# Two-layer graph attention followed by a routed mixture of experts

A Trainium2 kernel in raw Bass, and a series of changes to it. Each change is traced through the code, then its result is given.

Attention runs over G graphs, two layers each, with heads taken in pairs through an eight-slot `ring` (NC = 4, RING = 8, HP = 4, R = 32). For each slot Pool forms the negated scores, Vector applies the slope, the mask and a minimum, Scalar takes the exponential, Vector the reciprocal, and Pool scales. PE then transposes the slot, Scalar evacuates it, and PE mixes it with the head's features. The second stage ranks the gate scores, gathers token rows, runs shared and routed experts as three matmuls over high and low f32r parts, and adds the weighted rows into `out`. Each engine has its own stream, and absolute semaphore counts such as `R * L + RING * j + s + 1` order the streams against each other.

## The inputs

The reference program's inputs, by name, type and shape:

~~~text
x: float32 [4, 512, 512]
ctx_512: float32 [4, 512, 128]
L0_xattn_W0: float32 [8, 128, 64]
L0_xattn_a_self0: float32 [8, 64]
L0_xattn_a_neigh0: float32 [8, 64]
L0_xattn_b0: float32 [8, 64]
L0_xattn_W1: float32 [8, 512, 64]
L0_xattn_a_self1: float32 [8, 64]
L0_xattn_a_neigh1: float32 [8, 64]
L0_xattn_b1: float32 [8, 64]
L0_ffn_gate_w: float32 [16, 512]
L0_ffn_expert_up_w: float32 [16, 704, 512]
L0_ffn_expert_down_w: float32 [16, 512, 352]
L0_ffn_shared_up_w: float32 [1408, 512]
L0_ffn_shared_down_w: float32 [512, 704]
~~~

## The kernel

This version passes the check below. Parts that the changes do not touch are left out, as marked.

~~~python
import concourse.bass as bass
from concourse import mybir
from contextlib import ExitStack
def gat_then_experts(nc, x, ctxT, W0, as0, an0, b0, W1, as1, an1, b1, gateT, experts, out):
    f32 = mybir.dt.float32
    ALU = mybir.AluOpType
    ACT = mybir.ActivationFunctionType
    AX = mybir.AxisListType
    i32 = mybir.dt.int32
    f32r = mybir.dt.float32r
    G, N, D = x.shape
    P = 128
    NC = N // P
    H, F_IN, O = W0.shape
    KC = D // P
    TT = G * NC
    R = H * NC
    SLOPE = 0.2
    MASK = 1e10
    EPS = 1e-5
    RING = 2 * NC
    HP = H // 2
    AHEAD_X = 6
    AHEAD_E = 4
    FREE = 2
    T = G * N
    E = gateT.shape[1]
    NGR, TOPG, TOPK = 4, 2, 4
    EG = E // NGR
    U = experts.shape[0]
    SH = U - E
    WL = experts.shape[2]
    DC = 3
    I = (WL - DC * D) // (2 * KC)
    LASTD = I - (DC - 1) * P
    SS = SH * TT
    RS = T * TOPK // P + E - 1
    PADS = P
    UP = KC * 2 * I
    PIECES = ((0, UP // 2), (UP // 2, UP), (UP, WL))
    NP_ = len(PIECES)
    x_v = x.rearrange("g (c p) d -> p (g c) d", p=P)
    ctx = ExitStack()
    with ctx:
        def sb(name, shape, dt=f32):
            return ctx.enter_context(nc.sbuf_tensor(name, shape, dt))
        def pb(name, shape, dt=f32):
            return ctx.enter_context(nc.psum_tensor(name, shape, dt))
        def sem(name):
            return ctx.enter_context(nc.semaphore(name))
# ... lines 51 to 53 left out
        with nc.sbuf_tensor("attention", [P, 4 * WL], f32) as attention:
            pass
        split = ctx.enter_context(nc.sbuf_tensor("split", [P, 4 * WL], f32r))
        w_stage = sb("w_stage", [P, 2 * WL])
        at = [0]
        def shared_space(cols):
            at[0] += cols
            return attention[:, at[0] - cols:at[0]]
# ... lines 62 to 86 left out
        t_rows = nc.dram_tensor("t_rows", [H, N], f32, kind="Internal").ap()
# ... lines 88 to 147 left out
        xn_rows = nc.dram_tensor("xn_rows", [T + PADS, D], f32, kind="Internal").ap()
        BEFORE_COUNTS = TT // 2 - 1 - TT // 4
# ... lines 150 to 152 left out
        def hidden_ps(a, b):
            return f_ps[:, 0, a * P:b * P].rearrange("p (c q) -> p c q", q=P)
# ... lines 155 to 191 left out
        MC = 7
# ... lines 193 to 230 left out
        def _(sp):
# ... lines 232 to 245 left out
            with sp.Fori(0, G) as g:
                sp.wait_ge(feat_done, 2 * g + FREE)
                sp.dma_start(ctx_sb[:], ctxT[bass.ds(g, 1), :, :].rearrange("a f n -> f (a n)")).then_inc(ctx_in, 16)
                for l in range(2):
                    L = 2 * g + l
# ... lines 251 to 267 left out
            for i in range(2):
                sp.wait_ge(xn_out[i], 16 * (TT // 2 + 1))
            sp.wait_ge(turned, TT + FREE)
            def load_tile(t, i):
                sp.dma_start(xg[:, i, :], xn_rows[bass.ds(t * P, P), :]).then_inc(tile_in[i], 16)
            def load_expert(e, i, n):
                sp.wait_ge(raw_in, 16 * n)
                sp.sem_inc(sp_waited, 1)
                sp.wait_ge(lo_ready, NP_ * (n - 1))
                sp.dma_start(w_stage[:, i * WL:(i + 1) * WL],
                             experts[bass.ds(e, 1), :, :].rearrange("a p w -> p (a w)")).then_inc(raw_in, 16)
# ... lines 279 to 282 left out
            def store_tile(t, i):
                sp.wait_ge(y_ready, t + 1)
                sp.dma_start(out[bass.ds(t * P, P), :], y_sb[:, i, :]).then_inc(tile_out[i], 16)
            with sp.Fori(0, TT // 2 - 1) as j:
                for i in range(2):
                    sp.wait_ge(turned, TT + 2 * j + i + 1 + FREE)
                    load_tile(2 * j + i + 2, i)
                    store_tile(2 * j + i, i)
# ... lines 291 to 296 left out
        def _(pool):
# ... lines 298 to 323 left out
            def sum_step(L, j, s):
                h, c = 2 * j + s // NC, s % NC
                i, slot = (s // NC) % 2, s % RING
                if c == 0:
                    pool.wait_ge(t_in[i], 16 * (HP * L + j + s // RING + 1))
                    pool.wait_ge(scol_ready, H * L + h + 1)
                pool.wait_ge(T_done, R * L + RING * j + s + 1)
                pool.sem_inc(pool_waited, 1)
                nc.gpsimd.tensor_scalar(ring[:, slot, :], t_sb[:, i, :], scol[:, i, c:c + 1], 1.0,
                                        ALU.add, ALU.mult).then_inc(x_ready, 1)
            def head_pair(L, j, last):
                for s in range(RING):
                    if not (last and s + AHEAD_X >= RING):
                        sum_step(L, j, s + AHEAD_X)
                    if s % 2 == 0:
                        pool.wait_ge(rec_ready, R // 2 * L + HP * j + s // 2 + 1)
                        pool.sem_inc(pool_waited, 1)
                    nc.gpsimd.tensor_scalar(ring[:, s, :], ring[:, s, :], rec[:, s:s + 1], 1.0,
                                            ALU.mult, ALU.mult).then_inc(alpha_ready, 1)
            with pool.Fori(0, G) as g:
                for l in range(2):
                    L = 2 * g + l
# ... lines 346 to 351 left out
            for u in range(SH):
                for n, (a, b) in enumerate(PIECES):
                    pool.wait_ge(hi_ready, NP_ * u + n + 1)
                    hi, lo = 2 * u * WL, (2 * u + 1) * WL
                    nc.gpsimd.tensor_tensor(split[:, lo + a:lo + b], w_stage[:, u * WL + a:u * WL + b],
                                            split[:, hi + a:hi + b].bitcast(f32), ALU.subtract).then_inc(lo_ready, 1)
            def shared_gate(s):
                pool.wait_ge(silu_done, s + 1)
                nc.gpsimd.tensor_tensor(hid[:], sg[:], up_sb, ALU.mult).then_inc(hid_ready, 1)
            def shared_x_low(t, i):
                pool.wait_ge(xT_ready, TT + t + 1)
                nc.gpsimd.tensor_tensor(xT_lo[:, i, :, :], xT_sb, xT_hi[:, i, :, :].bitcast(f32), ALU.subtract).then_inc(xT_split, 1)
            def shared_hidden_low(s):
                pool.wait_ge(hidT_ready, s + 1)
                nc.gpsimd.tensor_tensor(hidT_lo[:, 0:DC - 1, :], hidT[:, 0:DC - 1, :], hidT_hi[:, 0:DC - 1, :].bitcast(f32), ALU.subtract)
                nc.gpsimd.tensor_tensor(hidT_lo[0:LASTD, DC - 1, :], hidT[0:LASTD, DC - 1, :],
                                        hidT_hi[0:LASTD, DC - 1, :].bitcast(f32), ALU.subtract).then_inc(hidT_split, 1)
            def shared_add(t, i, nth):
                pool.wait_ge(sum_copied, t + 1)
                pool.wait_ge(tile_out[i], 16 * nth + 16)
                pool.sem_inc(pool_waited, 1)
                nc.gpsimd.tensor_tensor(y_sb[:, i, :], sum_sb[:], x_sb[:, bass.ds(t, 1), :].rearrange("p a d -> p (a d)"),
                                        ALU.add).then_inc(y_ready, 1)
            def shared_tile(t, i, nth, first=False):
                shared_gate(2 * t)
                shared_hidden_low(2 * t)
                if not first:
                    shared_add(t - 1, 1 - i, nth)
                shared_gate(2 * t + 1)
                shared_x_low(t + 1, 1 - i)
                shared_hidden_low(2 * t + 1)
            def gather(r, i, copies):
                pool.wait_ge(turned, 2 * TT + r - 1 + FREE)
                nc.gpsimd.tensor_copy(gidx[:, i:i + 1], idx_tab[:, bass.ds(r, 1)]).then_inc(idx_copied, 1)
                pool.wait_ge(idx_copied, copies)
                pool.sem_inc(pool_waited, 1)
                nc.gpsimd.indirect_dma_start(xg[:, i, :], None, xn_rows, bass.IndirectOffsetOnAxis(ap=gidx[:, i:i + 1], axis=0),
                                             bounds_check=T + PADS - 1, oob_is_err=True).then_inc(xg_in[i], 16)
            def scatter(r, i, copies, first=False):
                nc.gpsimd.tensor_copy(sidx[:, i:i + 1], idx_tab[:, bass.ds(r, 1)]).then_inc(idx_copied, 1)
                if not first:
                    pool.wait_ge(added, 16 * r)
                pool.wait_ge(idx_copied, copies)
                pool.wait_ge(y_ready, TT + r + 1)
                pool.sem_inc(pool_waited, 1)
                nc.gpsimd.indirect_dma_start(out, bass.IndirectOffsetOnAxis(ap=sidx[:, i:i + 1], axis=0), y_sb[:, i, :], None,
                                             bounds_check=T + PADS - 1, oob_is_err=True, compute_op=ALU.add).then_inc(added, 16)
            shared_x_low(0, 0)
            shared_tile(0, 0, 0, first=True)
# ... lines 401 to 430 left out
        def _(act):
# ... lines 432 to 434 left out
            def exp_step(L, r, slot):
                act.wait_ge(e_ready, R * L + r + 1)
                nc.scalar.activation(ring[:, slot, :], ring[:, slot, :], ACT.Exp, bias=mx[:, slot:slot + 1], scale=-1.0,
                                     accum_out=rsum[:, slot:slot + 1]).then_inc(p_ready, 1)
            def elu_parts_step(L, l, j, i):
                half = slice(O * i, O * i + O)
                act.wait_ge(mixed, H * L + 2 * j + i + 1)
                if i == 0:
                    act.wait_ge(hT_ready, HP * L + j + 1)
                nc.scalar.activation(pos[half, :], o_ps[half, i, :], ACT.Relu, bias=b_col[half, l, bass.ds(j, 1)])
                nc.scalar.activation(neg[half, :], o_ps[half, i, :], ACT.Relu, scale=-1.0,
                                     bias=b_neg[half, l, bass.ds(j, 1)]).then_inc(parts_ready, 1)
                if i == 1:
                    act.wait_ge(parts_ready, H * L + 2 * j + 2 + FREE)
                    nc.scalar.activation(neg[:], neg[:], ACT.Exp, scale=-1.0).then_inc(elu_parts, 1)
            def head_pair(L, l, j, first, last):
                for s in range(RING):
                    r = RING * j + s
                    act.wait_ge(T_done, R * L + r + 1 + RING)
                    c = s % NC
                    nc.scalar.activation(eT[:, s // NC, :, c * P:(c + 1) * P], tr_ps[:, s % 2, :, :], ACT.Copy).then_inc(evac_done, 1)
                    if c == 0 and not first:
                        elu_parts_step(L, l, j - 1, s // NC)
                    if not (last and s + AHEAD_E >= RING):
                        exp_step(L, r + AHEAD_E, (s + AHEAD_E) % RING)
            with act.Fori(0, G) as g:
                for l in range(2):
                    L = 2 * g + l
# ... lines 463 to 472 left out
            def copy_turned(n, i):
                act.wait_ge(turned, n + 1 + FREE)
                nc.scalar.activation(xT[i], tr_ps[:, i, :, :], ACT.Copy).then_inc(xT_ready, 1)
            for u in range(SH):
                act.wait_ge(raw_in, 16 * (u + 1))
                for a, b in PIECES:
                    nc.scalar.activation(split[:, 2 * u * WL + a:2 * u * WL + b], w_stage[:, u * WL + a:u * WL + b], ACT.Copy).then_inc(hi_ready, 1)
                with act.Fori(0, TT // 4) as j:
                    for i in range(2):
                        copy_turned(u * (TT // 2) + 2 * j + i, i)
            act.wait_ge(shift_done, 1)
            nc.scalar.activation(score[:], score[:], ACT.Exp).then_inc(exp_done, 1)
            def split_high(i, p):
                a, b = PIECES[p]
                nc.scalar.activation(split[:, bass.ds(i * 2 * WL + a, b - a)], w_stage[:, bass.ds(i * WL + a, b - a)], ACT.Copy).then_inc(hi_ready, 1)
            def silu(s):
                act.wait_ge(up_done, s + 1)
                nc.scalar.activation(sg[:], o_ps[:, 0, 0:I], ACT.Silu).then_inc(silu_done, 1)
            def x_high(n, i):
                act.wait_ge(turned, TT + n + 1 + FREE)
                nc.scalar.activation(xT_hi[:, i, :, :], tr_ps[:, i, :, :], ACT.Copy).then_inc(xT_ready, 1)
            def hidden_high(s):
                act.wait_ge(hid_turned, s + 1)
                nc.scalar.activation(hidT_hi[:, 0:DC - 1, :], hidden_ps(0, DC - 1), ACT.Copy)
                nc.scalar.activation(hidT_hi[0:LASTD, DC - 1, :], f_ps[0:LASTD, 0, (DC - 1) * P:DC * P], ACT.Copy).then_inc(hidT_ready, 1)
            def shared_silu(s):
                act.wait_ge(up_done, s + 1)
                nc.scalar.activation(sg[:], o_ps[:, 0, 0:I], ACT.Silu)
                nc.scalar.activation(up_sb, o_ps[:, 1, 0:I], ACT.Copy).then_inc(silu_done, 1)
            def shared_x(t, i):
                act.wait_ge(turned, TT + t + 1 + FREE)
                nc.scalar.activation(xT_sb, tr_ps[:, i, :, :], ACT.Copy)
                nc.scalar.activation(xT_hi[:, i, :, :], tr_ps[:, i, :, :], ACT.Copy).then_inc(xT_ready, 1)
            def shared_hidden(s):
                act.wait_ge(hid_turned, s + 1)
                for out_, in_ in ((hidT, hidden_ps), (hidT_hi, hidden_ps)):
                    nc.scalar.activation(out_[:, 0:DC - 1, :], in_(0, DC - 1), ACT.Copy)
                    last = nc.scalar.activation(out_[0:LASTD, DC - 1, :], in_(DC - 1, DC)[0:LASTD].rearrange("p c q -> p (c q)"), ACT.Copy)
                last.then_inc(hidT_ready, 1)
            def shared_sum(t, first=False):
                act.wait_ge(down_done, SH * (t + 1))
                if not first:
                    act.wait_ge(y_ready, t)
                nc.scalar.activation(sum_sb[:], f_ps[:, 2, :], ACT.Copy).then_inc(sum_copied, 1)
            def shared_tile(t, i, first=False):
                shared_silu(2 * t)
                shared_hidden(2 * t)
                if not isinstance(t, int) or t > 0:
                    shared_sum(t - 1, first)
                shared_silu(2 * t + 1)
                shared_x(t + 1, 1 - i)
                shared_hidden(2 * t + 1)
            shared_x(0, 0)
            shared_tile(0, 0)
            shared_tile(1, 1, first=True)
            shared_tile(2, 0)
            with act.Fori(1, TT // 2 - 1) as j:
                shared_tile(2 * j + 1, 1)
                shared_tile(2 * j + 2, 0)
            shared_silu(SS - 2)
            shared_hidden(SS - 2)
            act.wait_ge(raw_in, 16 * (SH + 1))
            split_high(0, 0)
            shared_sum(TT - 2)
            shared_silu(SS - 1)
            split_high(0, 1)
            x_high(TT, 0)
            shared_hidden(SS - 1)
            act.wait_ge(down_done, SS - 1)
            split_high(0, 2)
            def slot(r, i, last=False):
                if last:
                    silu(SS + r)
                    hidden_high(SS + r)
                    return
                new = act.value_load(ctl[0:1, 2, bass.ds(r, 1)], min_val=0, max_val=1)
                with act.If(new):
                    expert = act.value_load(ctl[0:1, 0, bass.ds(r, 1)], min_val=0, max_val=E - 1)
                    half = expert % 2
                    silu(SS + r)
                    act.wait_ge(raw_in, 16 * (SH + expert + 2))
                    x_high(TT + r + 1, 1 - i)
                    split_high(1 - half, 0)
                    hidden_high(SS + r)
                    split_high(1 - half, 1)
                    act.wait_ge(down_done, SS + r)
                    split_high(1 - half, 2)
                with act.Else():
                    silu(SS + r)
                    x_high(TT + r + 1, 1 - i)
                    hidden_high(SS + r)
            with act.Fori(0, (RS - 1) // 2) as j:
                slot(2 * j, 0)
                slot(2 * j + 1, 1)
            slot(RS - 1, 0, last=True)
        @block.vector
        def _(dve):
            made = [0]
            def then(ins):
                made[0] += 1
                ins.then_inc(setup_dve, 1)
                dve.wait_ge(setup_dve, made[0])
            dve.wait_ge(w_in, 16 * (1 + KC + 6))
            for l, w in ((0, w0_sb), (1, w1_sb)):
                for k in range(w.shape[1]):
                    for n in range(2):
                        then(nc.vector.tensor_tensor(prod[:], w[:, k, :, :].rearrange("p h o -> p (h o)"),
                                                     att_bc[:, 2 * l + n, :], ALU.mult))
                        then(nc.vector.tensor_reduce(out=wa[:, l + k, n * H:(n + 1) * H],
                                                     in_=prod[:].rearrange("p (h o) -> p h o", h=H),
                                                     op=ALU.add, axis=AX.X, negate=True))
            nc.vector.tensor_scalar(b_neg[:], b_col[:], -1.0, None, ALU.mult).then_inc(wa_ready, 1)
            for t in range(TT):
                if t % NC == 0:
# ... lines 587 to 591 left out
            then(last)
            nc.vector.tensor_scalar(rstd[:], mv[:, :, 1], EPS, None, ALU.add).then_inc(var_done, 1)
            dve.wait_ge(std_done, 1)
            then(nc.vector.reciprocal(rstd[:], rstd[:]))
            def score_step(L, j, k):
                s = 2 * k
                dve.wait_ge(x_ready, R * L + RING * j + s + 2)
                nc.vector.scalar_tensor_tensor(ring[:, s:s + 2, :], ring[:, s:s + 2, :], SLOPE,
                                               ring[:, s:s + 2, :], ALU.mult, ALU.min).then_inc(z_ready, 1)
                dve.wait_ge(z_ready, R // 2 * L + HP * j + k + 1)
                dve.sem_inc(dve_waited, 1)
                for m in range(2):
                    nc.vector.tensor_tensor_reduce(
                        out=ring[:, s + m, :], in0=ring[:, s + m, :], in1=nmask[:, (s + m) % NC, :],
                        scale=1.0, scalar=3.0e38, op0=ALU.add, op1=ALU.min,
                        accum_out=mx[:, s + m:s + m + 1]).then_inc(e_ready, 1)
            def reciprocal_step(L, j, k):
                s = (2 * k) % RING
                dve.wait_ge(p_ready, R * L + RING * j + 2 * k + 2)
                nc.vector.reciprocal(rec[:, s:s + 2], rsum[:, s:s + 2]).then_inc(rec_ready, 1)
            def column_step(h, i):
                nc.vector.tensor_copy(scol[:, i, :], negs[:, :, bass.ds(h, 1)].rearrange("p c a -> p (c a)")).then_inc(scol_ready, 1)
            def weight_step(L, h, i):
                dve.wait_ge(parts_ready, H * L + h - 1 + FREE)
                nc.vector.tensor_copy(head_feat[:, i, :, :], feat[:, :, bass.ds(O * h, O)]).then_inc(head_feat_ready, 1)
            def elu_step(L, j):
                dve.wait_ge(elu_parts, HP * L + j + 1)
                nc.vector.scalar_tensor_tensor(hT[:, bass.ds(j, 1), :].rearrange("p a n -> p (a n)"), neg[:], -1.0, pos[:],
                                               ALU.add, ALU.add).then_inc(hT_ready, 1)
            def head_pair(L, j, first, last):
                for k in range(1, HP):
                    score_step(L, j, k)
                    reciprocal_step(L, j, k - 1)
                    if k % 2 == 1 and not last:
                        column_step(2 * j + k // 2 + 2, k // 2)
                    if k == 1 and not first:
                        weight_step(L, 2 * j - 1, 1)
                    if k == 3:
                        weight_step(L, 2 * j, 0)
                if not last:
                    score_step(L, j + 1, 0)
                reciprocal_step(L, j, HP - 1)
                if not first:
                    elu_step(L, j - 1)
            with dve.Fori(0, G) as g:
                for c in range(NC):
                    t = NC * g + c
                    nc.vector.tensor_scalar(nmask[:, c, :], x_sb[:, bass.ds(t, 1), :].rearrange("p a d -> p (a d)"),
                                            mv[:, bass.ds(t, 1), 0:1].rearrange("p a d -> p (a d)"),
                                            rstd[:, bass.ds(t, 1)], ALU.subtract, ALU.mult).then_inc(mask_step, 1)
                for c in range(NC):
                    dve.wait_ge(mask_step, 2 * NC * g + c + 1)
                    nc.vector.tensor_scalar(nmask[:, c, :], nmask[:, c, :], -1.0, -MASK, ALU.add, ALU.mult).then_inc(mask_step, 1)
                for l in range(2):
                    L = 2 * g + l
                    dve.wait_ge(st_done, L + 1)
                    nc.vector.tensor_copy(st_sb[:], o_ps[0:2 * H, 0, :]).then_inc(st_copied, 1)
                    dve.wait_ge(s_turned, L + 1)
                    nc.vector.tensor_copy(negs[:], o_ps[:, 1, 0:NC * 2 * H].rearrange("p (c h) -> p c h", c=NC)[:, :, 0:H]).then_inc(s_copied, 1)
                    dve.wait_ge(s_copied, L + 1)
                    for i in range(2):
                        column_step(i, i)
                    dve.wait_ge(feat_done, L + 1 + FREE)
                    nc.vector.tensor_copy(feat[:], f_ps[:]).then_inc(feat_copied, 1)
                    dve.wait_ge(feat_copied, L + 1)
                    score_step(L, 0, 0)
                    head_pair(L, 0, True, False)
                    with dve.Fori(1, HP - 1) as j:
                        head_pair(L, j, False, False)
                    head_pair(L, HP - 1, False, True)
                    weight_step(L, H - 1, 1)
                    elu_step(L, HP - 1)
                for j in range(HP):
                    dve.wait_ge(h_turned, HP * g + j + 1)
                    xt = x_sb[:, bass.ds(NC * g, NC), j * P:(j + 1) * P]
                    nc.vector.tensor_tensor(xt, xt, f_ps[:, j, :].rearrange("p (c q) -> p c q", c=NC), ALU.add).then_inc(x2_ready, 1)
            steps = [0]
            def step(ins):
                steps[0] += 1
                ins.then_inc(route_step, 1)
                return steps[0]
            def after(n):
                dve.wait_ge(route_step, n)
            def wide(ap, n):
                return ap.unsqueeze(len(ap.shape)).to_broadcast(list(ap.shape) + [n])
# ... lines 677 to 682 left out
            after(n)
            nc.vector.tensor_scalar(rstd[:], mv[:, :, 1], EPS, None, ALU.add).then_inc(var2_done, 1)
            dve.wait_ge(std2_done, 1)
            after(step(nc.vector.reciprocal(rstd[:], rstd[:])))
            with dve.Fori(0, TT // 2) as j:
                for i in range(2):
                    t = 2 * j + i
                    dve.wait_ge(turned, t - 1 + FREE)
                    dve.wait_ge(xn_out[i], 16 * j + 16)
                    nc.vector.tensor_scalar(xg[:, i, :], x_sb[:, bass.ds(t, 1), :].rearrange("p a d -> p (a d)"),
# ... lines 693 to 702 left out
            after(step(nc.vector.tensor_tensor(score[:], score[:], wide(rtot[:], E), ALU.mult)))
            def ranks(out_, in_, scratch, n):
                last = step(nc.vector.memset(out_, 0.0))
                for f in range(n):
                    step(nc.vector.tensor_tensor(scratch[:, :, 0:f + 1], wide(in_[:, :, f], f + 1), in_[:, :, 0:f + 1], ALU.is_gt))
                    if f + 1 < n:
                        step(nc.vector.tensor_tensor(scratch[:, :, f + 1:n], wide(in_[:, :, f], n - f - 1), in_[:, :, f + 1:n], ALU.is_ge))
                    after(steps[0])
                    last = step(nc.vector.tensor_tensor(out_, out_, scratch, ALU.add))
                    after(last)
# ... lines 713 to 718 left out
            ranks(rank[:], score[:], cmp[:], E)
            nc.vector.tensor_scalar(sel[:], rank[:], float(TOPK), None, ALU.is_lt).then_inc(sel_ready, 1)
            dve.wait_ge(sel_ready, 1)
            after(step(nc.vector.tensor_tensor(comb[:], score[:], sel[:], ALU.mult)))
# ... lines 723 to 776 left out
            def split_low(i, p, count_before):
                a, b = PIECES[p]
                dve.wait_ge(hi_ready, count_before + p + 1)
                nc.vector.tensor_tensor(split[:, bass.ds((i * 2 + 1) * WL + a, b - a)], w_stage[:, bass.ds(i * WL + a, b - a)],
                                        split[:, bass.ds(i * 2 * WL + a, b - a)].bitcast(f32), ALU.subtract).then_inc(lo_ready, 1)
            def gate(r):
                dve.wait_ge(silu_done, SS + r + 1)
                nc.vector.tensor_tensor(hid[:], sg[:], o_ps[:, 1, 0:I], ALU.mult).then_inc(hid_ready, 1)
            def x_low(r, i):
                dve.wait_ge(xT_ready, 2 * TT + r + 1)
                nc.vector.tensor_tensor(xT_lo[:, i, :, :], tr_ps[:, i, :, :], xT_hi[:, i, :, :].bitcast(f32), ALU.subtract).then_inc(xT_split, 1)
            def hidden_low(r):
                dve.wait_ge(hidT_ready, SS + r + 1)
                nc.vector.tensor_tensor(hidT_lo[:, 0:DC - 1, :], hidden_ps(0, DC - 1), hidT_hi[:, 0:DC - 1, :].bitcast(f32), ALU.subtract)
                nc.vector.tensor_tensor(hidT_lo[0:LASTD, DC - 1, :], f_ps[0:LASTD, 0, (DC - 1) * P:DC * P],
                                        hidT_hi[0:LASTD, DC - 1, :].bitcast(f32), ALU.subtract).then_inc(hidT_split, 1)
            def weigh(r, i, first=False):
                dve.wait_ge(down_done, SS + r + 1)
                if first:
                    dve.wait_ge(tile_out[i], 16 * (TT // 2 + 1))
                else:
                    dve.wait_ge(added, 16 * r - 16)
                nc.vector.tensor_scalar(y_sb[:, i, :], f_ps[:, 2, :], w_tab[:, bass.ds(r, 1)], None, ALU.mult).then_inc(y_ready, 1)
            def shared_add_last():
                dve.wait_ge(down_done, SS)
                dve.wait_ge(tile_out[1], 16 * (TT // 2))
                nc.vector.tensor_tensor(y_sb[:, 1, :], f_ps[:, 2, :], x_sb[:, TT - 1, :], ALU.add).then_inc(y_ready, 1)
            def slot(r, i, first=False, last=False):
                def weigh_before():
                    if first and i == 0:
                        shared_add_last()
                    else:
                        weigh(r - 1, 1 - i, first=first)
                if last:
                    gate(r)
                    weigh_before()
                    hidden_low(r)
                    return
                new = dve.value_load(ctl[0:1, 2, bass.ds(r, 1)], min_val=0, max_val=1)
                with dve.If(new):
                    expert = dve.value_load(ctl[0:1, 0, bass.ds(r, 1)], min_val=0, max_val=E - 1)
                    half = expert % 2
                    pieces = NP_ * SH + NP_ * (expert + 1)
                    gate(r)
                    x_low(r + 1, 1 - i)
                    split_low(1 - half, 0, pieces)
                    hidden_low(r)
                    weigh_before()
                    split_low(1 - half, 1, pieces)
                    split_low(1 - half, 2, pieces)
                with dve.Else():
                    gate(r)
                    x_low(r + 1, 1 - i)
                    weigh_before()
                    hidden_low(r)
# ... lines 832 to 843 left out
        def _(pe):
            pe.wait_ge(consts, 1)
            pe.wait_ge(w_in, 16 * (1 + KC + 6))
            pe.wait_ge(wa_ready, 1)
            def transpose_step(L, j, s, wait_copy=True):
                r = RING * j + s
                pe.wait_ge(alpha_ready, R * L + r + 1)
                if wait_copy:
                    pe.wait_ge(evac_done, R * L + r - 1)
                for m in range(NC):
                    last = nc.tensor.transpose(tr_ps[:, s % 2, m, :], ring[:, s % RING, m * P:(m + 1) * P], ident[:])
                last.then_inc(T_done, 1)
            def mix_step(L, h, i, m):
                if m == 0:
                    pe.wait_ge(evac_done, R * L + NC * h + NC)
                    pe.wait_ge(head_feat_ready, H * L + h + 1)
                    pe.wait_ge(parts_ready, H * L + h - 1 + FREE)
                done = nc.tensor.matmul(o_ps[O * i:O * i + O, i, :], head_feat[:, i, m, :], eT[:, i, m, :],
                                        start=(m == 0), stop=(m == NC - 1))
                if m == NC - 1:
                    done.then_inc(mixed, 1)
            def head_pair(L, j, last):
                for s in range(RING):
                    if not (last and s + NC >= RING):
                        transpose_step(L, j, s + NC)
                    mix_step(L, 2 * j + s // NC, s // NC, s % NC)
            with pe.Fori(0, G) as g:
                for l in range(2):
                    L = 2 * g + l
                    w = w0_sb if l == 0 else w1_sb
                    K = 1 if l == 0 else KC
                    def lhs(k):
                        return ctx_sb[:] if l == 0 else hT[:, k, :]
# ... lines 877 to 909 left out
            with pe.Fori(0, TT // 2) as j:
                for i in range(2):
                    pe.wait_ge(xn_ready, 2 * j + i + 1)
                    for k in range(KC):
                        last = nc.tensor.transpose(tr_ps[:, i, k, :], xg[:, i, k * P:(k + 1) * P], ident[:])
                    last.then_inc(turned, 1)
                for i in range(2):
                    pe.wait_ge(xT_ready, 2 * j + i + 1)
                    for k in range(KC):
                        last = nc.tensor.matmul(f_ps[:, 3, bass.ds((2 * j + i) * E, E)], xT[i][:, k, :], gate_sb[:, k, :],
                                                start=(k == 0), stop=(k == KC - 1))
                    last.then_inc(logits_done, 1)
            def counts():
                pe.wait_ge(moe_consts, MC)
                pe.wait_ge(sel_ready, 1)
                nc.tensor.matmul(f_ps[:, 3, 0:E], tri[:], sel[:, 0, :], start=True, stop=True)
                nc.tensor.matmul(f_ps[:, 3, E:TT * E], tri[:], sel[:, 1:TT, :].rearrange("p t e -> p (t e)"), start=True, stop=False)
                for t in reversed(range(TT - 1)):
                    nc.tensor.matmul(f_ps[:, 3, (t + 1) * E:TT * E].rearrange("p (t e) -> p t e", e=E), ones[:],
                                     sel[:, t:t + 1, :].to_broadcast([P, TT - 1 - t, E]), start=False, stop=(t == 0))
                for t in range(TT):
                    last = nc.tensor.matmul(f_ps[:, 1, 0:E], ones[:], sel[:, t, :], start=(t == 0), stop=(t == TT - 1))
                last.then_inc(counted, 1)
            def enter(t, i, first=False, last=False):
                pe.wait_ge(entry_ready, t + 1)
                for k in range(TOPK):
                    done = nc.tensor.matmul(f_ps[:, 1, 0:2 * RS], row_hot[:, i, k, :],
                                            entry[:, i, k, :, :].rearrange("p a s -> p (a s)"),
                                            start=(first and k == 0), stop=(last and k == TOPK - 1))
                done.then_inc(entered, 1)
            def turn(n, i, arrived, count):
                pe.wait_ge(arrived, count)
                for k in range(KC):
                    last = nc.tensor.transpose(tr_ps[:, i, k, :], xg[:, i, k * P:(k + 1) * P], ident[:])
                last.then_inc(turned, 1)
            def up(n, i, s, half):
                pe.wait_ge(xT_split, n + 1)
                for part in range(2):
                    for k in range(KC):
                        at = half * 2 * WL + (2 * k + part) * I
                        hi, lo = split[:, bass.ds(at, I)], split[:, bass.ds(at + WL, I)]
                        nc.tensor.matmul(o_ps[:, part, 0:I], xT_hi[:, i, k, :], hi, start=(k == 0), stop=False)
                        nc.tensor.matmul(o_ps[:, part, 0:I], xT_hi[:, i, k, :], lo, start=False, stop=False)
                        last = nc.tensor.matmul(o_ps[:, part, 0:I], xT_lo[:, i, k, :], hi, start=False, stop=(k == KC - 1))
                last.then_inc(up_done, 1)
            def down(s, half, free, first=True, final=True, load=lambda: None):
                pe.wait_ge(hidT_split, s + 1)
                if free is not None:
                    pe.wait_ge(y_ready, free)
                for c in range(DC):
                    rows = P if c < DC - 1 else LASTD
                    at = half * 2 * WL + UP + c * D
                    if c == DC - 1:
                        loaded = load()
                    hi, lo = split[0:rows, bass.ds(at, D)], split[0:rows, bass.ds(at + WL, D)]
                    nc.tensor.matmul(f_ps[:, 2, :], hidT_hi[0:rows, c, :], hi, start=(first and c == 0), stop=False)
                    nc.tensor.matmul(f_ps[:, 2, :], hidT_hi[0:rows, c, :], lo, start=False, stop=False)
                    last = nc.tensor.matmul(f_ps[:, 2, :], hidT_lo[0:rows, c, :], hi, start=False, stop=(final and c == DC - 1))
                last.then_inc(down_done, 1)
                return loaded
            def turn_hidden(s):
                pe.wait_ge(hid_ready, s + 1)
                for c in range(DC):
                    rows = P if c < DC - 1 else LASTD
                    last = nc.tensor.transpose(f_ps[0:rows, 0, c * P:(c + 1) * P], hid[:, c * P:c * P + rows], ident[:])
                last.then_inc(hid_turned, 1)
            def shared_up(t, i, u):
                up(t, i, 2 * t + u, u)
            def shared_down(t, u, **load):
                if u == 0 and (not isinstance(t, int) or t > 0):
                    pe.wait_ge(sum_copied, t)
                return down(2 * t + u, u, None, first=(u == 0), final=(u == 1), **load)
            def shared_tile(t, i, turn_next, between=lambda u: None):
                shared_down(t - 1, 0)
                turn_hidden(2 * t - 1)
                shared_up(t, i, 0)
                between(0)
                shared_down(t - 1, 1)
                turn_hidden(2 * t)
                shared_up(t, i, 1)
                between(1)
                turn_next()
# ... lines 992 to 994 left out
            turn_hidden(0)
            pe.wait_ge(lo_ready, NP_ * SH)
            shared_up(0, 0, 1)
            turn(1, 1, tile_in[1], 16)
            def tile_pair(j, between=lambda t, i, u: None):
                for i in range(2):
                    t = 2 * j + 1 + i
                    shared_tile(t, 1 - i, lambda: turn(t + 1, i, tile_in[i], 16 * (j + 1) + 16),
                                lambda u: between(t, i, u))
# ... lines 1004 to 1008 left out
            BT = BEFORE_COUNTS
            def enters(first, final=False):
                def between(t, i, u):
                    enter(2 * (t - (2 * BT + 1)) + u, u, first and i == 0 and u == 0, final and i == 1 and u == 1)
                return between
            tile_pair(BT, enters(True))
            with pe.Fori(BT + 1, TT // 2 - 2) as j:
                tile_pair(j, enters(False))
            tile_pair(TT // 2 - 2, enters(False, True))
            shared_tile(TT - 1, 1, lambda: turn(TT, 0, xg_in[0], 16))
            def expert_of(r):
                return pe.value_load(ctl[0:1, 0, bass.ds(r, 1)], min_val=0, max_val=E - 1)
            def routed_up(r, i, expert):
                pe.wait_ge(lo_ready, NP_ * (SH + expert) + NP_ - 1)
                up(TT + r, i, SS + r, expert % 2)
            def routed_down(r, expert, load=lambda: None):
                pe.wait_ge(lo_ready, NP_ * (SH + expert) + NP_)
                return down(SS + r, expert % 2, TT + r, load=load)
            shared_down(TT - 1, 0)
            turn_hidden(SS - 1)
            routed_up(0, 0, 0)
            turn(TT + 1, 1, xg_in[1], 16)
            e1 = shared_down(TT - 1, 1, load=lambda: expert_of(1))
            turn_hidden(SS)
            routed_up(1, 1, e1)
            turn(TT + 2, 0, xg_in[0], 32)
            carried = [pe.alloc_register(f"carried_expert{i}") for i in range(2)]
            pe.reg_mov(carried[0], 0)
            pe.reg_mov(carried[1], e1)
            with pe.Fori(0, (RS - 3) // 2) as j:
                for i in range(2):
                    r = 2 * j + i
                    expert = pe.snap(carried[i], min_val=0, max_val=E - 1)
                    later = routed_down(r, expert, load=lambda: expert_of(r + 2))
                    turn_hidden(SS + r + 1)
                    routed_up(r + 2, i, later)
                    pe.reg_mov(carried[i], later)
                    turn(TT + r + 3, 1 - i, xg_in[1 - i], 16 * (j + 2 + i))
            rest = [pe.snap(c, min_val=0, max_val=E - 1) for c in carried]
            last = routed_down(RS - 3, rest[0], load=lambda: expert_of(RS - 1))
            turn_hidden(SS + RS - 2)
            routed_up(RS - 1, 0, last)
            routed_down(RS - 2, rest[1])
            turn_hidden(SS + RS - 1)
            routed_down(RS - 1, last)
_IN = ("x", "ctxT", "W0", "as0", "an0", "b0", "W1", "as1", "an1", "b1", "gateT", "experts")
def kernel(**inputs):
    import numpy as np
    import concourse.bacc as bacc
    from concourse import mybir
    from concourse.bass_utils import run_bass_kernel_spmd
    a = {n.replace("L0_xattn_", "").replace("L0_ffn_", ""): np.asarray(v) for n, v in inputs.items()}
    P, D, I, E = 128, 512, 352, 16
    def up_rows(w):
        return w.T.reshape(D // P, P, 2 * I).transpose(1, 0, 2).reshape(P, -1)
    def down_rows(w):
        full = np.zeros((3 * P, D), w.dtype)
        full[:I] = w.T
        return full.reshape(3, P, D).transpose(1, 0, 2).reshape(P, -1)
    units = [(a["expert_up_w"][e], a["expert_down_w"][e]) for e in range(E)]
    S = 2 * I
    for u in range(2):
        rows = slice(u * I, (u + 1) * I)
        units.append((np.concatenate([a["shared_up_w"][0:S][rows], a["shared_up_w"][S:2 * S][rows]]),
                      a["shared_down_w"][:, rows]))
    experts = np.stack([np.concatenate([up_rows(u), down_rows(d)], axis=1) for u, d in units])
    arrays = dict(zip(_IN, (a["x"], a["ctx_512"].transpose(0, 2, 1), a["W0"], a["a_self0"], a["a_neigh0"], a["b0"],
                            a["W1"], a["a_self1"], a["a_neigh1"], a["b1"], a["gate_w"].T, experts)))
    arrays = {n: np.ascontiguousarray(v) for n, v in arrays.items()}
    nc = bacc.Bacc("TRN2", target_bir_lowering=False, num_devices=1)
    args = [nc.dram_tensor(f"in_{n}", v.shape, mybir.dt.from_np(v.dtype), kind="ExternalInput").ap() for n, v in arrays.items()]
    T = a["x"].shape[0] * a["x"].shape[1]
    out = nc.dram_tensor("out_rows", (T + P, D), mybir.dt.float32, kind="ExternalOutput").ap()
    gat_then_experts(nc, *args, out)
    r = run_bass_kernel_spmd(nc, [{f"in_{n}": v for n, v in arrays.items()}], core_ids=[0])
    return r.results[0]["out_rows"][:T].reshape(a["x"].shape)
~~~

## The check

Each version is built for the chip and then run in the instruction-level simulator with its race detector on. The run must end, and the outputs must be finite and agree with the reference within bounds. A version can fail by a data race (a PSUM bank conflict among them), a semaphore race, a deadlock, NaN or inf, wrong values, a read of memory that it has not written, or a refusal by the build. The simulator fills memory that was never written with NaN and refuses most reads of bytes that still belong to an earlier tile.

## Change 1, to the kernel above

~~~diff
--- before.py
+++ after.py
@@ -619,18 +619,16 @@
                 nc.vector.scalar_tensor_tensor(hT[:, bass.ds(j, 1), :].rearrange("p a n -> p (a n)"), neg[:], -1.0, pos[:],
                                                ALU.add, ALU.add).then_inc(hT_ready, 1)
             def head_pair(L, j, first, last):
-                for k in range(1, HP):
+                for k in range(HP):
                     score_step(L, j, k)
-                    reciprocal_step(L, j, k - 1)
+                    if not (first and k == 0):
+                        reciprocal_step(L, j, k - 1)
                     if k % 2 == 1 and not last:
                         column_step(2 * j + k // 2 + 2, k // 2)
                     if k == 1 and not first:
                         weight_step(L, 2 * j - 1, 1)
                     if k == 3:
                         weight_step(L, 2 * j, 0)
-                if not last:
-                    score_step(L, j + 1, 0)
-                reciprocal_step(L, j, HP - 1)
                 if not first:
                     elu_step(L, j - 1)
             with dve.Fori(0, G) as g:
@@ -654,11 +652,11 @@
                     dve.wait_ge(feat_done, L + 1 + FREE)
                     nc.vector.tensor_copy(feat[:], f_ps[:]).then_inc(feat_copied, 1)
                     dve.wait_ge(feat_copied, L + 1)
-                    score_step(L, 0, 0)
                     head_pair(L, 0, True, False)
                     with dve.Fori(1, HP - 1) as j:
                         head_pair(L, j, False, False)
                     head_pair(L, HP - 1, False, True)
+                    reciprocal_step(L, HP - 1, HP - 1)
                     weight_step(L, H - 1, 1)
                     elu_step(L, HP - 1)
                 for j in range(HP):
~~~

The first `score_step` of each pair now opens its own `head_pair`, and each pair's last `reciprocal_step` runs in the next pair's `k == 0` turn, or after `head_pair(L, HP - 1, False, True)`. Two things are to be checked: whether `reciprocal_step(L, j, -1)` yields the previous pair's final `p_ready` count and `rec` columns, and whether `elu_step(L, j - 1)` can finish before `score_step(L, j + 1, 0)`.

`reciprocal_step` uses `s = (2 * k) % RING` and waits for `R * L + RING * j + 2 * k + 2`. With k = -1 that is s = 6 and R*L + 8j. For pair j - 1 and k = 3 it is s = 6 and R*L + 8(j - 1) + 8. Both name columns 6:8 and the same count. A layer holds 3 calls in the first pair, 4 in each of three more and one after them, 16 in all, which is `R // 2`.

`elu_step(L, j - 1)` needs the `elu_parts` increment that Scalar issues at s = 4 of pair j, ahead of that turn's `exp_step`. Scalar has by then taken exponentials only through row 8j + 7, covered by the pair's own `score_step` calls k = 0 to 3. The transpose of row 8j + 4 needs Pool's scaling at s = 4 and so `rec_ready` 16L + 4j + 3, raised at k = 3. Head 2j - 1 is mixed from the `weight_step` at k = 1. All of these precede `elu_step` on Vector, and none needs `score_step(L, j + 1, 0)`.

Verdict: it passes the check.

Result: the version passed the check.

## Change 2, on top of change 1

~~~diff
--- before.py
+++ after.py
@@ -656,7 +656,6 @@
                     with dve.Fori(1, HP - 1) as j:
                         head_pair(L, j, False, False)
                     head_pair(L, HP - 1, False, True)
-                    reciprocal_step(L, HP - 1, HP - 1)
                     weight_step(L, H - 1, 1)
                     elu_step(L, HP - 1)
                 for j in range(HP):
~~~

The `reciprocal_step(L, HP - 1, HP - 1)` that follows the last `head_pair` of each layer is removed from the Vector engine's stream. Two things are to be checked: whether `rec_ready` still reaches every count that Pool's `head_pair` waits for in the last pair, and whether `weight_step(L, H - 1, 1)` and `elu_step(L, HP - 1)` still get the `parts_ready` and `elu_parts` counts they wait for.

Take L = 0. Vector's first pair calls `reciprocal_step` at k = 1, 2, 3, and the three later pairs call it four times each, starting with the previous pair's last step. That makes 3 + 12 = 15 increments of `rec_ready`. In pair 3 at s = 6, Pool waits for `R // 2 * L + HP * j + s // 2 + 1` = 12 + 3 + 1 = 16. Pool stops with `alpha_ready` at 30.

In the last pair `elu_step(L, 2)` gets its third `elu_parts` from Scalar's s = 4 turn, and `weight_step(L, H - 1, 1)` needs `parts_ready` at six plus `FREE`, where pairs 0 to 2 supply the six. `elu_step(L, HP - 1)` then waits for a fourth `elu_parts`. Scalar's `head_pair` handles only `j - 1`, so the fourth lies beyond its pair 3.

Scalar cannot leave pair 3. At s = 6 it waits for the 31st transpose, PE's `transpose_step(L, 3, 6)` waits for `alpha_ready` 31, Pool waits for `rec_ready` 16, and Vector's next reciprocal belongs to the next layer, behind `elu_step`. The circle is closed.

Verdict: it deadlocks.

Result: the version deadlocked.

~~~text
DeadlockException: Deadlock detected!
simulate(): machine quiescent with 7 timeline(s) still parked — deadlock:
  Core 0: DVE waits for ACT, ACT waits for PE, PE waits for PL, PL waits for DVE.
  The program has branches, so an instruction said to be still to come may never run.
  Core 0: DVE is stuck at I-2603 (TensorScalarPtr, kernel.py:619): elu_parts (Sem134) is 3 and must be >= 4. ACT I-1245 (Activation, kernel.py:449) adds 1 on each pass of its loop, and ACT is stuck in that loop at I-1356; 5 more instructions would add to it.
  Core 0: ACT is stuck at I-1356 (Activation, kernel.py:455): T_done (Sem130) is 38 and must be >= 39. PE I-3960 (Matmult, kernel.py:851) adds 1 on each pass of its loop, and PE is stuck in that loop at I-4177; 31 more instructions would add to it.
[cut]
~~~

## Change 3, on top of change 1

~~~diff
--- before.py
+++ after.py
@@ -652,6 +652,7 @@
                     dve.wait_ge(feat_done, L + 1 + FREE)
                     nc.vector.tensor_copy(feat[:], f_ps[:]).then_inc(feat_copied, 1)
                     dve.wait_ge(feat_copied, L + 1)
+                    score_step(L, 0, 0)
                     head_pair(L, 0, True, False)
                     with dve.Fori(1, HP - 1) as j:
                         head_pair(L, j, False, False)
~~~

A call `score_step(L, 0, 0)` is added before `head_pair(L, 0, True, False)`, whose loop now begins at `k = 0`. Two things are to be checked: whether slots 0 and 1 of `ring` receive the slope and the `nmask` addition exactly once per pair, and whether the increments of `z_ready` and `e_ready` match the absolute counts that `score_step` and `exp_step` wait for.

Take L = 0. The added call waits for `x_ready` 2, raises `z_ready` to 1 and waits for that 1. Its two `tensor_tensor_reduce` instructions then write slots 0 and 1 and raise `e_ready` to 2. The k = 0 turn of `head_pair` calls `score_step(L, 0, 0)` again. Its `x_ready` wait for 2 is already met, and its `scalar_tensor_tensor` reads `ring[:, 0:2, :]` at once.

The reduces signal only through `e_ready`, and Vector waits on nothing they raise before that read. The earlier `z_ready` wait covers the first call's slope instruction, not its reduces. The Trainium skill's page "VectorE: DVE Perf Modes" says that the drain does not make a same-engine read after a write safe without a semaphore. The read of slot 0 is therefore unordered against the reduce that wrote it, which is a data race.

The counts are a second fault. The repeat lifts `z_ready` to 2 and `e_ready` to 4, so `exp_step` for row 2 could pass its wait for 3 before slot 2 is scored, and slots 0 and 1 take slope and mask twice. The race comes first, at the opening instruction of the second call.

Verdict: it fails with a data race.

Result: the version failed with a data race.

~~~text
RaceCondition: Single-core race (core 0)
READ(attention) without proper synchronization with prior op WRITE(attention) which is DVE instruction #70, but this READ is only synchronized with DVE instructions through #69.
Prior Instruction I-2359 : DVE TENSOR_TENSOR_REDUCE_ADD_MIN out=[dt.float32@attention_set+8192:[[17408, 128], [1, 512]], dt.float32@mx_set:[[8, 128], [1, 1]]] in=[dt.float32@attention_set+8192:[[17408, 128], [1, 512]], dt.float32@attention_set+2048:[[17408, 128], [1, 512]], 300000000000000000000000000000000000000, 1] isa_opcode=174 verify=True op_name=TENSOR_TENSOR_REDUCE_ADD_MIN rd1_en=True subdim=0 shape=CustomDveShape.TTSS imm2=0.0 row=1 perf_max=0 stateful=False 
[cut]
~~~
